# A change to a kernel

A Trainium2 kernel in raw Bass. Each change is traced through the code before it is run; then its result is given, and at the end why.

## The inputs

From the reference program:

~~~python
kernel_name = 'mk_adaln_d1_jaxref_r4_ac8eb7'
~~~

The reference program's inputs, by name, type and shape:

~~~text
L0_attn_input_tensor: float32 [8, 1024, 256]
L0_attn_Wx: float32 [512, 256]
L0_attn_Wz: float32 [512, 256]
L0_attn_conv_w: float32 [512, 1, 4]
L0_attn_conv_b: float32 [512]
L0_attn_Wb: float32 [512, 512]
L0_attn_Wc: float32 [512, 512]
L0_attn_Wdt: float32 [8, 512]
L0_attn_b_dt: float32 [8]
L0_attn_log_a: float32 [8]
L0_attn_d_param: float32 [8]
L0_attn_gn_w: float32 [512]
L0_attn_gn_b: float32 [512]
L0_attn_Wout: float32 [256, 512]
L0_ffn_attention_mask: float32 [4, 1, 1024, 1024]
L0_ffn_position_ids: int32 [4, 1024]
L0_ffn_router_w: float32 [256, 1]
L0_ffn_router_b: float32 [1]
L0_ffn_wq: float32 [256, 256]
L0_ffn_wk: float32 [256, 256]
L0_ffn_wv: float32 [256, 256]
L0_ffn_wo: float32 [256, 256]
L0_ffn_w1: float32 [256, 1024]
L0_ffn_w2: float32 [1024, 256]
L0_ffn_ln1: float32 [256]
L0_ffn_ln2: float32 [256]
L0_c: float32 [8, 256]
L0_wmod: float32 [256, 1536]
~~~

## The kernel

This version passes the check below. Parts that the changes do not touch are left out, as marked.

~~~python
from contextlib import ExitStack
import concourse.bass as bass
from concourse import mybir
from concourse.alu_op_type import AluOpType as ALU
F32 = mybir.dt.float32
BF16 = mybir.dt.bfloat16
I32 = mybir.dt.int32
U32 = mybir.dt.uint32
ACT = mybir.ActivationFunctionType
AX = mybir.AxisListType
P = 128
NB, L, D = 8, 1024, 256
MB = 4
INNER, HEADS, STATE, TAPS = 512, 8, 64, 4
T = L // P
KD, KC = D // P, INNER // P
HALF = L // 2
NG = 4
ROWS = 3 * NG
FH, HD, F = 16, 16, 1024
KSEL = L // 8
NSEL = KSEL - 1
# ... lines 23 to 27 left out
ROUND = 12582912.0
TWO_PI = (6.28125, 0.0019352436065673828, 6.35732715934e-08)
# ... lines 30 to 36 stand in the diff
def later(b):
    return not isinstance(b, int) or b > 0
class Chain:
    def __init__(self, sem, name):
        self.sem, self.name, self.k = sem, name, 0
    def __call__(self, eng, b, ins):
        ins.then_inc(self.sem, 1)
        self.k += 1
        eng.wait_ge(self.sem, at(self.sem, b, self.k))
    def end(self):
        assert self.k == CHAINS[self.name], (self.name, self.k)
        self.k = 0
class Ring:
    def __init__(self, banks, filled, drained):
        self.banks, self.filled, self.drained = banks, filled, drained
    def bank(self, q):
        return self.banks[q % 4]
    def full(self, b, q):
        return self.filled[q % 4], at(self.filled[q % 4], b, q // 4 + 1)
    def read(self, b, q):
        return self.drained[q % 4], at(self.drained[q % 4], b, q // 4 + 1)
def adaln_block(nc, x, wxT, wzT, wbT, wcT, wdtT, woT, cols, bdt, loga, mask, pos, rw, rb,
                wqkv, wo, w1, w2, lncols, cT, wmod, out):
    ctx = ExitStack()
    with ctx:
        def sb(name, shape, dt=F32):
            return ctx.enter_context(nc.sbuf_tensor(name, shape, dt))
        def chunk(c):
            return slice((c % 4) * P, (c % 4) * P + P)
        def sig(name, per=1):
            sem = ctx.enter_context(nc.semaphore(name))
            PER_BATCH[id(sem)] = per
            return sem
        mod_d = nc.dram_tensor("mod_scratch", (NB, 6 * D), F32, kind="Internal").ap()
        x1_d = nc.dram_tensor("x1_scratch", (L, D), F32, kind="Internal").ap()
        wx_s = sb("wx_s", [P, KD, INNER])
# ... lines 73 to 106 left out
        mc = sb("mc", [P, 4])
        modrow = sb("modrow", [P, 4, D])
        xr = sb("xr", [P, T, D])
        hT = sb("hT", [P, KD, L])
# ... lines 111 to 114 left out
        CT = sb("CT", [P, 2, KC, HALF])
        EC = sb("EC", [P, KC * L])
# ... lines 117 to 156 left out
        den = sb("den", [P, FH])
# ... lines 158 to 167 left out
        h2 = EC[:, 0:T * D].rearrange("p (t n) -> p t n", t=T)
        wog_s = CT[:, 0, 0:2, :].rearrange("p a n -> p (a n)").rearrange("p (k n) -> p k n", k=KC)
        rwc, cg, sg = CT[:, 1, 0, 0:D], CT[:, 1, 0, D:2 * D], CT[:, 1, 1, 0:D]
# ... lines 171 to 182 left out
        scr = EC[:, 0:2048].rearrange("p (h n) -> p h n", h=FH)
        AT = EC[:, 2048:4096].rearrange("p (h n) -> p h n", h=FH)
# ... lines 185 to 190 left out
        Pm = Mt[:, 0, :].rearrange("p (t n) -> p t n", t=T)
        mrows = Mt[:, 1, :]
# ... lines 193 to 201 stand in the diff
        junkd = Mt[:, 0, 0:2 * D].rearrange("p (a n) -> p a n", a=2)
        mcin_s = sb("mcin_s", [P, KD, NB])
        mcin = mcin_s[:, :, :]
        wmod_s = xT[:, 0:3, :].rearrange("p k n -> p (k n)")[:, 0:KD * 6 * D].rearrange("p (k n) -> p k n", k=KD)
        mod8 = CT[0:NB, 1, :, :].rearrange("p a n -> p (a n)")[:, 0:6 * D]
        sgn8, abs8 = EC[0:NB, L:L + D], EC[0:NB, L + D:L + 2 * D]
        ps = [ctx.enter_context(nc.psum_tensor(f"ps{i}", [P, 512], F32)) for i in range(8)]
# ... lines 209 to 263 left out
        hn2_ready = sig("hn2_ready", T)
        w_ready = sig("w_ready", T)
        rows2_ready = sig("folded_rows_ready")
        c0_ready = sig("router_constant_ready")
        gd_ready = sig("gated_by_dve_ready", 4)
        wcol_ready = sig("wcol_ready")
        base_ready = sig("base_ready", 4)
        x1_stored = sig("x1_stored", 64)
        base_stored = sig("base_stored", 64)
        G_ready = sig("compare_ready", T)
        P_ready = sig("onehot_ready", T)
        gidx_ready = sig("gidx_ready")
        xs_loaded = sig("xs_gathered", 16)
        m_loaded = sig("mask_gathered", 16)
# ... lines 278 to 282 left out
        fs2_ready = sig("ffn_rms2_ready")
        frr2_ready = sig("ffn_rms2_inv")
# ... lines 285 to 290 stand in the diff
        mx_ready = sig("max_ready", 4)
        prob_ready = sig("prob_ready", FH)
        hnb_ready = sig("ffn_hn2_ready")
        so_ready = sig("proc_ready")
        scattered = sig("scattered", 16)
        def ring(name, banks, jobs):
# ... lines 297 to 308 stand in the diff
        first_loads = ((bdt_s[:, :], bdt), (arow[:, :], loga.partition_broadcast(P)), (cols_s[:, :, :], cols), (wx_s[:, :, :], kp(wxT)),
# ... lines 310 to 316 left out
        def _(sp):
            sp.dma_start(mcin, cT.rearrange("(k p) n -> p k n", p=P)).then_inc(mload, 16)
            sp.dma_start(wmod_s[:, :, 0:2 * D], kp(wmod)[:, :, 0:2 * D]).then_inc(mload, 16)
            sp.dma_start(xin[:, :, :], x[0, :, :].rearrange("(t p) n -> p t n", p=P)).then_inc(x_loaded, 16)
            sp.dma_start(wmod_s[:, :, 2 * D:], kp(wmod)[:, :, 2 * D:]).then_inc(mload2, 16)
            for dst, src in first_loads:
                sp.dma_start(dst, src).then_inc(wload, 16)
            for dst, src in mixer_loads:
                sp.dma_start(dst, src).then_inc(wload2, 16)
            for dst, src in ffn_loads:
                sp.dma_start(dst, src).then_inc(fload, 16)
# ... lines 328 to 330 left out
            def loads(b):
                if later(b):
                    sp.wait_ge(so_ready, at(so_ready, b - 1, 1))
                if later(b):
                    sp.wait_ge(scattered, at(scattered, b - 1, 16))
# ... lines 336 to 340 left out
            def prefetch(b):
                sp.wait_ge(sc_filled, at(sc_filled, b, 8))
                sp.wait_ge(bt_filled, at(bt_filled, b, 4))
                sp.dma_start(xin[:, :, :], x[bass.ds(b + 1, 1), :, :].rearrange("a (t p) n -> p (a t) n", p=P)
                             ).then_inc(x_loaded, 16)
            def stores(b):
                for j in range(4):
                    rows = slice(2 * j, 2 * j + 2)
                    sp.wait_ge(x1_ready, at(x1_ready, b, j + 1))
                    sp.dma_start(x1_d[2 * j * P:2 * (j + 1) * P, :].rearrange("(t p) n -> p t n", p=P),
                                 xr[:, rows, :]).then_inc(x1_stored, 16)
                for j in range(4):
                    rows = slice(2 * j, 2 * j + 2)
                    sp.wait_ge(base_ready, at(base_ready, b, j + 1))
                    sp.dma_start(out[bass.ds(b * L + 2 * j * P, 2 * P), :].rearrange("(t p) n -> p t n", p=P),
                                 h2[:, rows, :]).then_inc(base_stored, 16)
            loads(0)
            prefetch(0)
            stores(0)
            for b in range(1, NB - 1):
                loads(b)
                prefetch(b)
                stores(b)
            loads(NB - 1)
            stores(NB - 1)
            sp.wait_ge(x1_stored, at(x1_stored, NB - 1, 64))
            sp.wait_ge(base_stored, at(base_stored, NB - 1, 64))
            sp.wait_ge(scattered, at(scattered, NB - 1, 16))
        @block.gpsimd
        def _(pool):
            g = nc.gpsimd
# ... lines 372 to 376 left out
            def ln_in(b, half):
                q, o = slice(4 * half, 4 * half + 4), 3 * half
                pool.wait_ge(var_ready, at(var_ready, b, half + 1))
                g.tensor_tensor(rstd[:, q], rstd[:, q], mhalf[:, q], ALU.pow).then_inc(rstd_ready, 1)
                pool.wait_ge(rstd_ready, at(rstd_ready, b, o + 1))
                g.tensor_tensor(mrs[:, q], mv[:, q, 0], rstd[:, q], ALU.mult).then_inc(rstd_ready, 1)
                pool.wait_ge(rstd_ready, at(rstd_ready, b, o + 2))
                g.tensor_tensor(mrs[:, q], mrs[:, q], negone[:, q], ALU.mult).then_inc(rstd_ready, 1)
            link(g.memset(ident[:, :], 0.0))
            link(g.affine_select(out=ident[:, :], in_=ident[:, :], compare_op=ALU.not_equal, fill=1.0,
                                 base=0, pattern=[[-1, P]], channel_multiplier=1))
# ... lines 388 to 391 left out
            link(g.affine_select(out=tri[:, :], in_=tri[:, :], compare_op=ALU.is_gt, fill=0.0,
                                 base=0, pattern=[[1, P]], channel_multiplier=-1))
            link(g.memset(causal[:, :, :], 0.0))
            link(g.affine_select(out=causal[:, :, :], in_=causal[:, :, :], compare_op=ALU.is_ge, fill=MASKED,
                                 base=0, pattern=[[0, 4], [1, P]], channel_multiplier=-1))
# ... lines 397 to 409 left out
            link(g.affine_select(out=upto[:, :], in_=upto[:, :], compare_op=ALU.is_ge, fill=0.0,
                                 base=0, pattern=[[1, P]], channel_multiplier=-1))
# ... lines 412 to 464 left out
            def fold_rows(b):
# ... lines 466 to 468 left out
                g.tensor_tensor(sg, modrow[:, 1, :], modrow[:, 3, :], ALU.mult).then_inc(rows2_ready, 1)
            def out_(b):
# ... lines 471 to 473 left out
                for half in range(2):
                    for k in range(2):
                        s = slice(half * HALF, (half + 1) * HALF)
                        pool.wait_ge(yn_ready, at(yn_ready, b, half * KC + k + 1))
                        g.tensor_tensor(xT[:, k, s], xT[:, k, s], zs[:, k, s], ALU.mult).then_inc(g_ready, 1)
                for j in range(4):
# ... lines 480 to 493 stand in the diff
                pool.wait_ge(gidx_ready, at(gidx_ready, b, 1))
                pool.wait_ge(x1_stored, at(x1_stored, b, 64))
                take_waits()
                g.indirect_dma_start(xs, None, x1_d[:, :], bass.IndirectOffsetOnAxis(ap=xidx[:, 0:1], axis=0)
                                     ).then_inc(xs_loaded, 16)
                g.indirect_dma_start(mrows, None, mask, bass.IndirectOffsetOnAxis(ap=midx[:, 0:1], axis=0)
                                     ).then_inc(m_loaded, 16)
# ... lines 501 to 506 stand in the diff
                                ).then_inc(after, 1)
            def scatter(b):
                pool.wait_ge(so_ready, at(so_ready, b, 1))
                pool.wait_ge(base_stored, at(base_stored, b, 64))
                take_waits()
# ... lines 512 to 526 stand in the diff
                carry_columns(b, 0, range(KC))
# ... lines 528 to 538 left out
        def _(act):
# ... lines 540 to 543 left out
            a.activation(mod8[:, 0:2 * D], ps[4][0:NB, :], ACT.Copy).then_inc(setup_act, 1)
# ... lines 545 to 547 left out
            for j in (1, 2):
                act.wait_ge(setup_pe, j + 2)
                a.activation(mod8[:, 2 * j * D:2 * (j + 1) * D], ps[4 + j][0:NB, :], ACT.Copy).then_inc(setup_act, 1)
            def ln_apply(b, half):
                act.wait_ge(rstd_ready, at(rstd_ready, b, 3 * half + 3))
# ... lines 553 to 568 stand in the diff
                    for k in range(KC):
                        s = xT[:, k, half * HALF:(half + 1) * HALF]
                        a.activation(s, s, ACT.Identity, bias=gab[:, 3, k:k + 1], scale=gab[:, 2, k:k + 1]
                                     ).then_inc(yn_ready, 1)
            def second_norm(b):
                for j in range(4):
                    act.wait_ge(mrsb_ready, at(mrsb_ready, b, j + 1))
                    for t in (2 * j, 2 * j + 1):
                        a.activation(h2[:, t, :], xr[:, t, :], ACT.Identity, bias=mrsb[:, t:t + 1],
                                     scale=rstdb[:, t:t + 1]).then_inc(hn2_ready, 1)
# ... lines 579 to 585 stand in the diff
                        ins = a.activation(xcv[:, m, o:o + HALF], bank[:, :], ACT.Copy)
                        ins.then_inc(proj.drained[q % 4], 1)
            def last_tap(b, half):
# ... lines 589 to 595 stand in the diff
            def x_silu(b, half, pair):
                for m in (2 * pair, 2 * pair + 1):
                    s = xT[:, m, half * HALF:(half + 1) * HALF]
                    act.wait_ge(conv_ready, at(conv_ready, b, half * KC + m + 1))
                    a.activation(s, s, ACT.Silu).then_inc(xT_ready, 1)
            def z_silu(b, half, pair):
                for m in (2 * pair, 2 * pair + 1):
                    q = J_Z + half * KC + m
                    act.wait_ge(*proj.full(b, q))
                    a.activation(zs[:, m, half * HALF:(half + 1) * HALF], proj.bank(q)[:, :], ACT.Silu
                                 ).then_inc(proj.drained[q % 4], 1)
            def softplus(b):
                a.preload_act_table_set("natural_log_exp_and_others")
                act.wait_ge(u_ready, at(u_ready, b, 1))
                a.activation(ue, ue, ACT.Exp, scale=-1.0).then_inc(l_ready, 1)
                act.wait_ge(l_ready, at(l_ready, b, 1))
                a.activation(ul, ue, ACT.Ln, bias=1.0).then_inc(l_ready, 1)
# ... lines 613 to 636 left out
            def scan(b, last):
# ... lines 638 to 644 left out
                def tokens(c):
# ... lines 646 to 651 left out
                    a.activation(XB[:, c % 2, 0, :], ps[6][:, :], ACT.Copy).then_inc(Xd_ready, 1)
                decay(0)
                tokens(0)
                for c in range(1, T):
                    tokens(c)
# ... lines 657 to 662 stand in the diff
                    act.wait_ge(*ffn.full(b, F_WROW + j))
                    bank = ffn.bank(F_WROW + j)
                    ins = a.activation(wrow[:, j * HALF:(j + 1) * HALF], bank[:, :], ACT.Copy)
                    ins.then_inc(ffn.drained[(F_WROW + j) % 4], 1)
            def ffn_hnT(b):
                act.wait_ge(*ffn.full(b, F_HNT))
                bank = ffn.bank(F_HNT)
                ins = a.activation(hnT_, bank[:, 0:D], ACT.Copy)
                ins.then_inc(ffn.drained[F_HNT % 4], 1)
# ... lines 672 to 678 stand in the diff
                a.activation(sc_[:, :, :], ang[:, :, :], ACT.Sin).then_inc(sin_ready, 1)
            def ffn_qT(b):
                for j, dst in ((F_QT, qT), (F_KT, kT)):
                    act.wait_ge(*ffn.full(b, j))
                    bank = ffn.bank(j)
                    ins = a.activation(dst.rearrange("p m n -> p (m n)"), bank[:, :], ACT.Copy)
                    ins.then_inc(ffn.drained[j % 4], 1)
            def ffn_softmax(b):
                for h in range(FH):
                    if h % 4 == 0:
                        act.wait_ge(mx_ready, at(mx_ready, b, h // 4 + 1))
                    a.activation(scr[:, h, 0:NSEL], scr[:, h, 0:NSEL], ACT.Exp, bias=mx[:, h:h + 1],
                                 accum_out=den[:, h:h + 1]).then_inc(prob_ready, 1)
            def ffn_AT(b):
                for j in range(4):
                    act.wait_ge(*ffn.full(b, F_AT + j))
                    bank = ffn.bank(F_AT + j)
                    ins = a.activation(AT[0:NSEL, 4 * j:4 * j + 4, :].rearrange("p t n -> p (t n)"),
# ... lines 697 to 706 stand in the diff
                ins = a.activation(hnT_, bank[:, 0:D], ACT.Copy)
                ins.then_inc(ffn.drained[F_HNBT % 4], 1)
            def ffn_gelu(b):
                for j in range(2):
                    act.wait_ge(*ffn.full(b, F_W1 + j))
                    bank = ffn.bank(F_W1 + j)
                    ins = a.activation(gT[:, 4 * j:4 * j + 4, :].rearrange("p t n -> p (t n)"), bank[:, :],
# ... lines 714 to 721 stand in the diff
                if f is None:
# ... lines 723 to 768 left out
                    ffn_gelu(f)
# ... lines 770 to 775 stand in the diff
            batch(0, None)
            for b in range(1, NB - 1):
                batch(b, b - 1)
            batch(NB - 1, NB - 2, last=True)
# ... lines 780 to 793 left out
        def _(dve):
# ... lines 795 to 802 left out
            def ln_stats(b, tiles):
                dve.wait_ge(x_loaded, at(x_loaded, b, 16))
                for t in tiles:
                    ins = v.bn_stats(st6[:, t, :], xin[:, t, :])
                    if t % 4 == 3:
# ... lines 808 to 814 stand in the diff
                q = slice(4 * half, 4 * half + 4)
# ... lines 816 to 850 left out
            def conv(b, half, m2):
                pair = (2 * m2, 2 * m2 + 1)
                for tap in range(TAPS - 1):
                    for m in pair:
# ... lines 855 to 861 left out
                        elif m == pair[1]:
                            chV(dve, b, ins)
            def conv_first_half(b):
# ... lines 865 to 871 stand in the diff
            def dt_rows(b):
                dve.wait_ge(*proj.full(b, J_DT))
                v.tensor_scalar(uq, proj.bank(J_DT)[:, 0:256], bdt_s[:, :], None, ALU.add
                                ).then_inc(proj.drained[J_DT % 4], 1)
            def dt_cols(b):
                dve.wait_ge(*proj.full(b, J_UT))
                src = proj.bank(J_UT)[:, 0:256].rearrange("p (t q r) -> p q t r", t=2, q=4)[:, :, :, 0:HEADS]
                v.tensor_copy(ut.rearrange("p (q t h) -> p q t h", q=4, t=2), src
                              ).then_inc(proj.drained[J_UT % 4], 1)
                dve.wait_ge(*proj.read(b, J_UT))
                v.scalar_tensor_tensor(ue, ut, -1.0, ut, ALU.mult, ALU.max).then_inc(u_ready, 1)
            def decay_steps(b):
                dve.wait_ge(l_ready, at(l_ready, b, 2))
                chD(dve, b, v.scalar_tensor_tensor(dtt, ut, 0.0, ul, ALU.max, ALU.add))
                v.tensor_tensor(da.rearrange("p (c h) -> p c h", c=T), dtt.rearrange("p (c h) -> p c h", c=T),
                                arow[:, :].unsqueeze(1).broadcast_to([P, T, HEADS]), ALU.mult).then_inc(da_ready, 1)
# ... lines 888 to 1069 left out
            def ffn_onehot(b):
                dve.wait_ge(G_ready, at(G_ready, b, T))
                chR(dve, b, v.tensor_tensor(rank[:, :], later_[:, :], above[:, :], ALU.subtract))
                dve.wait_ge(*ffn.full(b, F_RANK))
                v.tensor_tensor(rank[:, :], rank[:, :], ffn.bank(F_RANK)[:, 0:T], ALU.add
                                ).then_inc(ffn.drained[F_RANK % 4], 1)
                dve.wait_ge(*ffn.read(b, F_RANK))
# ... lines 1077 to 1079 left out
            def ffn_pick(b):
                v.tensor_scalar(moff[:, :], boff[:, :], float((MB - 1) * L), None, ALU.min)
                dve.wait_ge(*ffn.full(b, F_IDX))
                bank = ffn.bank(F_IDX)
                ins = v.tensor_copy(self_[:, 0:1], bank[:, 0:1])
                ins.then_inc(ffn.drained[F_IDX % 4], 1)
                dve.wait_ge(*ffn.read(b, F_IDX))
                v.tensor_copy(xidx[:, :], self_[:, 0:1])
                v.tensor_scalar(gidx[:, :], self_[:, 0:1], boff[:, :], None, ALU.add)
# ... lines 1089 to 1094 stand in the diff
                take_waits()
                chR(dve, b, v.bn_aggr(sm[:, 8:10], st1[:, :]))
# ... lines 1097 to 1110 left out
                v.tensor_scalar(hn, hs, sm[:, 3:4], None, ALU.mult).then_inc(hn_ready, 1)
# ... lines 1112 to 1132 left out
            def ffn_rope(b):
# ... lines 1134 to 1136 left out
                ins.then_inc(ffn.drained[F_QK % 4], 1)
                dve.wait_ge(*ffn.read(b, F_QK))
# ... lines 1139 to 1148 left out
                v.tensor_tensor(qkr[:, :, :, 0:HD].rearrange("p s h n -> p (s h) n"),
                                qk.rearrange("p (h n) -> p h n", n=HD),
                                rt.rearrange("p (h n) -> p h n", n=HD), ALU.add).then_inc(rope_ready, 1)
                dve.wait_ge(*ffn.full(b, F_MSEL))
# ... lines 1153 to 1162 stand in the diff
                                           ALU.mult, ALU.add).then_inc(ffn.drained[q % 4], 1)
# ... lines 1164 to 1180 stand in the diff
                bank = ffn.bank(q)
                ins = v.tensor_tensor(x1s, hs, bank[:, 0:D], ALU.add)
                ins.then_inc(ffn.drained[q % 4], 1)
# ... lines 1184 to 1188 left out
                v.tensor_scalar(hn, x1s, sm[:, 5:6], None, ALU.mult).then_inc(hnb_ready, 1)
            def ffn_end(b):
                q = F_W2
                dve.wait_ge(*ffn.full(b, q))
                bank = ffn.bank(q)
                ins = v.tensor_tensor(x1s, x1s, bank[:, 0:D], ALU.add)
                ins.then_inc(ffn.drained[q % 4], 1)
# ... lines 1196 to 1199 left out
                v.tensor_tensor(x1s, x1s, xs, ALU.add).then_inc(so_ready, 1)
                chR.end()
            def batch(b, f, last=False):
# ... lines 1203 to 1209 left out
                    ffn_onehot(f)
                conv(b, 1, 1)
# ... lines 1212 to 1219 stand in the diff
                if f is not None:
# ... lines 1221 to 1230 stand in the diff
                    ffn_x1(f)
                    ffn_end(f)
# ... lines 1233 to 1238 left out
            batch(NB - 1, NB - 2, last=True)
            f = NB - 1
            out_(f)
# ... lines 1242 to 1252 stand in the diff
        def _(pe):
            t_ = nc.tensor
            def modulation(j):
                for k in range(KD):
# ... lines 1257 to 1270 left out
            def ln_in(b, half):
                if later(b):
                    if half == 0:
                        pe.wait_ge(Eg_ready, at(Eg_ready, b - 1, 2 * T))
                    else:
# ... lines 1276 to 1282 stand in the diff
                    ins.then_inc(proj.filled[q % 4], 1)
            def project(b, q, w, m, rhs, nk, half, first=False):
                if q >= 4:
                    pe.wait_ge(*proj.read(b, q - 4))
                bank = proj.bank(q)
                for k in range(nk):
                    if first and k % 2 == 0:
                        pe.wait_ge(xT_ready, at(xT_ready, b, 4 * half + k + 2))
                    ins = t_.matmul(bank[:, :], w[:, k, m * P:(m + 1) * P],
# ... lines 1292 to 1300 stand in the diff
            def dt_proj(b):
                pe.wait_ge(xT_ready, at(xT_ready, b, 8))
                pe.wait_ge(*proj.read(b, J_DT - 4))
# ... lines 1304 to 1307 left out
                ins.then_inc(proj.filled[J_DT % 4], 1)
            def dt_cols(b):
                pe.wait_ge(*proj.read(b, J_UT - 4))
                pe.wait_ge(*proj.read(b, J_DT))
                for i in range(2):
                    ins = t_.transpose(proj.bank(J_UT)[:, i * P:(i + 1) * P], uq[:, i * P:(i + 1) * P], ident[:, :])
                ins.then_inc(proj.filled[J_UT % 4], 1)
            def decay_sums(b):
                pe.wait_ge(*proj.read(b, J_CUM - 4))
# ... lines 1317 to 1321 left out
            def bc_proj(b, half, ms):
                for m in ms:
                    project(b, J_BC[half][m], wb_s if m < KC else wc_s, m % KC, xT, KC, half, first=m == 0)
# ... lines 1325 to 1460 left out
            def ffn_turn(b, q, src):
                if q >= 4:
                    pe.wait_ge(*ffn.read(b, q - 4))
                bank = ffn.bank(q)
                for k in range(KD):
                    ins = t_.transpose(bank[:, k * P:(k + 1) * P], src[:, k * P:(k + 1) * P], ident[:, :])
                ins.then_inc(ffn.filled[q % 4], 1)
# ... lines 1468 to 1485 left out
            def ffn_qkv(b):
                pe.wait_ge(*ffn.read(b, F_HNT))
                for q, o, w in ((F_QK, 0, 2 * D), (F_V, 2 * D, D)):
# ... lines 1489 to 1494 left out
                    ins.then_inc(ffn.filled[q % 4], 1)
            def ffn_qT(b):
                pe.wait_ge(rope_ready, at(rope_ready, b, 1))
                for s in range(2):
                    if F_QT + s >= 4:
                        pe.wait_ge(*ffn.read(b, F_QT + s - 4))
                    bank = ffn.bank(F_QT + s)
                    for m in range(4):
                        ins = t_.transpose(bank[:, m * P:(m + 1) * P],
                                           qkr[:, s, 4 * m:4 * m + 4, :].rearrange("p h n -> p (h n)"), ident[:, :])
                    ins.then_inc(ffn.filled[(F_QT + s) % 4], 1)
            def ffn_scores(b):
# ... lines 1507 to 1543 stand in the diff
            def ffn_w1(b):
                pe.wait_ge(*ffn.read(b, F_HNBT))
                for j in range(2):
                    if F_W1 + j >= 4:
                        pe.wait_ge(*ffn.read(b, F_W1 + j - 4))
# ... lines 1549 to 1554 left out
                    ins.then_inc(ffn.filled[(F_W1 + j) % 4], 1)
            def ffn_w2(b):
                if F_W2 >= 4:
                    pe.wait_ge(*ffn.read(b, F_W2 - 4))
                bank = ffn.bank(F_W2)
                pe.wait_ge(*ffn.read(b, F_W1 + 1))
                for f in range(FT):
                    ins = t_.matmul(bank[:, 0:D], gT[:, f, :], w2_s[:, f, :], start=f == 0, stop=f == FT - 1)
                ins.then_inc(ffn.filled[F_W2 % 4], 1)
            def batch(b, f):
# ... lines 1565 to 1574 stand in the diff
                x_proj(b, 1, range(4))
# ... lines 1576 to 1582 left out
                if f is None:
                    pe.wait_ge(wload2, 16 * len(mixer_loads))
# ... lines 1585 to 1597 stand in the diff
                    ffn_turn(f, F_HNT, hn)
                    ffn_mask(f)
                bc_proj(b, 1, (0,))
# ... lines 1601 to 1614 left out
                bc_proj(b, 1, (5,))
                if f is not None:
# ... lines 1617 to 1627 stand in the diff
                    ffn_turn(f, F_HNBT, hn)
# ... lines 1629 to 1652 left out
            ffn_qT(f)
# ... lines 1654 to 1661 stand in the diff
            ffn_w1(f)
# ... lines 1663 to 1699 left out
~~~

## The check

Each version is built for the chip and then run in the instruction-level simulator with its race detector on. The run must end, and the outputs must be finite and agree with the reference within bounds. A version can fail by a data race, a semaphore race, a deadlock, NaN or inf, wrong values, a read of memory that it has not written, or a refusal by the build. The simulator fills memory that was never written with NaN and refuses most reads of bytes that still belong to an earlier tile.

## Change 1, to the kernel above

~~~diff
--- before.py
+++ after.py
@@ -30,7 +30,7 @@
 SD_MOD, SD_MIX, SD_ALL = 10, 12, 16
 SP_ALL = 45
 DT_FLOOR = 2.0 ** -60
-CHAINS = {"A": 4, "V": 9, "D": 7, "S": 3, "G": 20, "R": 33, "O": 8}
+CHAINS = {"A": 4, "V": 9, "D": 7, "S": 3, "G": 20, "R": 44}
 PER_BATCH = {}
 def at(sem, b, k):
     return b * PER_BATCH[id(sem)] + k
@@ -193,9 +193,10 @@
         mT = XB[:, 0, :, :].rearrange("p a b -> p (a b)").rearrange("p (t n) -> p t n", t=T)
         gT = XB[:, 1, :, :].rearrange("p a b -> p (a b)").rearrange("p (t n) -> p t n", t=FT)
         ftmp = sb("ftmp", [P, 8, D])
-        xs, hs, hn, vs, ob, x1s, hnT_, oT_ = (ftmp[:, i, :] for i in range(8))
+        xs, hs, hn, vza, vzb, x1s, hnT_, oT_ = (ftmp[:, i, :] for i in range(8))
         hnT = hnT_.rearrange("p (k n) -> p k n", k=KD)
         oT = oT_.rearrange("p (k n) -> p k n", k=KD)
+        vz = ftmp[:, 3:5, :].rearrange("p a n -> p (a n)").rearrange("p (h n) -> p h n", h=FH)
         msel = Sbd[:, 0, :]
         junk = oT_
         junkt = XB[:, 1, :, :].rearrange("p a b -> p (a b)")
@@ -285,6 +286,8 @@
         hn_ready = sig("ffn_hn_ready")
         mclamp_ready = sig("mask_clamped")
         qkz_ready = sig("rope_pad_zero")
+        vz_ready = sig("v_pad_zero")
+        pn_ready = sig("prob_normalised", 4)
         ang_ready = sig("angles_ready")
         sin_ready = sig("sin_ready")
         rope_ready = sig("rope_ready")
@@ -297,12 +300,14 @@
             return Ring(banks, [sig(f"{name}_filled{i}", len(range(i, jobs, 4))) for i in range(4)],
                         [sig(f"{name}_drained{i}", len(range(i, jobs, 4))) for i in range(4)])
         proj = ring("proj", ps[0:4], 49)
-        ffn = ring("ffn", ps[4:8], 27)
-        J_H, J_X, J_Z, J_DT, J_UT, J_CUM, J_L, J_R, J_EC = 0, 4, 12, 28, 30, 32, 37, 38, 41
+        ffn = ring("ffn", ps[4:8], 26)
+        J_Z, J_DT, J_UT, J_CUM, J_L, J_R, J_EC = 12, 28, 30, 32, 37, 38, 41
+        J_H = ((0, 1), (4, 5))
+        J_X = ((2, 3, 6, 7), (8, 9, 10, 11))
         J_BC = ((20, 21, 22, 23, 24, 25, 26, 27), (29, 31, 33, 34, 35, 36, 39, 40))
-        (F_WROW, F_RANK, F_IDX, F_HNT, F_MT, F_MSEL, F_QK, F_V, F_QT, F_KT, F_SC, F_AT, F_AV, F_OT, F_WO,
-         F_HNBT, F_W1, F_W2) = 0, 2, 3, 4, 5, 7, 8, 9, 10, 11, 12, 16, 20, 21, 22, 23, 24, 26
-        chA, chV, chD, chS, chG, chR, chO = (Chain(sig("chain" + c, CHAINS[c]), c) for c in "AVDSGRO")
+        (F_WROW, F_RANK, F_IDX, F_HNT, F_MT, F_MSEL, F_QK, F_V, F_QT, F_KT, F_SC, F_AT, F_AV, F_WO,
+         F_HNBT, F_W1, F_W2) = 0, 2, 3, 4, 5, 7, 8, 9, 10, 11, 12, 16, 20, 21, 22, 23, 25
+        chA, chV, chD, chS, chG, chR = (Chain(sig("chain" + c, CHAINS[c]), c) for c in "AVDSGR")
         block = ctx.enter_context(nc.Block())
         def kp(w):
             return w.rearrange("(k p) n -> p k n", p=P)
@@ -480,14 +485,6 @@
                     pool.wait_ge(var2_ready, at(var2_ready, b, j + 1))
                     q = slice(2 * j, 2 * j + 2)
                     g.tensor_tensor(rstdb[:, q], rstdb[:, q], mhalf[:, q], ALU.pow).then_inc(rstd2_ready, 1)
-            def base(b, j):
-                q = slice(2 * j, 2 * j + 2)
-                pool.wait_ge(hn2_ready, at(hn2_ready, b, 2 * j + 2))
-                for i, row in enumerate((cg, sg)):
-                    chO(pool, b, g.tensor_tensor(h2[:, q, :], h2[:, q, :],
-                                                 row.unsqueeze(1).broadcast_to([P, 2, D]),
-                                                 ALU.add if i else ALU.mult))
-                g.tensor_tensor(h2[:, q, :], h2[:, q, :], xr[:, q, :], ALU.add).then_inc(base_ready, 1)
             def take_waits():
                 g.tensor_tensor(spare[:, 0:1], mhalf[:, 0:1], mhalf[:, 1:2], ALU.mult)
             def gather(b):
@@ -501,6 +498,7 @@
                 g.indirect_dma_start(posi[:, :], None, pos, bass.IndirectOffsetOnAxis(ap=midx[:, 0:1], axis=0)
                                      ).then_inc(pos_loaded, 16)
                 g.memset(qkr[:, :, :, HD:2 * HD], 0.0).then_inc(qkz_ready, 1)
+                g.memset(vz[:, :, :], 0.0).then_inc(vz_ready, 1)
             def small_pow(b, before, after, col):
                 pool.wait_ge(before, at(before, b, 1))
                 g.tensor_tensor(sm[:, col + 1:col + 2], sm[:, col:col + 1], mhalf[:, 0:1], ALU.pow
@@ -512,15 +510,9 @@
                 g.indirect_dma_start(out, bass.IndirectOffsetOnAxis(ap=gidx[0:NSEL, 0:1], axis=0),
                                      x1s[0:NSEL, :], None).then_inc(scattered, 16)
             def ffn_first(b):
-                pool.wait_ge(G_ready, at(G_ready, b, T))
-                base(b, 0)
-                base(b, 1)
                 gather(b)
                 small_pow(b, fv_ready, fr_ready, 0)
                 small_pow(b, fs_ready, frr_ready, 2)
-                base(b, 2)
-                base(b, 3)
-                chO.end()
                 small_pow(b, fs2_ready, frr2_ready, 4)
             def rest(b, f, last=False):
                 carry(b, 0)
@@ -553,16 +545,13 @@
                 for t in range(4 * half, 4 * half + 4):
                     a.activation(xin[:, t, :], xin[:, t, :], ACT.Identity, bias=mrs[:, t:t + 1],
                                  scale=rstd[:, t:t + 1]).then_inc(xn_ready, 1)
-            def ln_in(b):
+            def ln_rows(b, half):
                 act.wait_ge(mc_ready, at(mc_ready, b, 1))
-                for half in range(2):
-                    for k in range(KD):
-                        q = J_H + half * KD + k
-                        act.wait_ge(*proj.full(b, q))
-                        bank = proj.bank(q)
-                        act_in = a.activation(hT[:, k, half * HALF:(half + 1) * HALF], bank[:, :], ACT.Identity,
-                                              bias=mc[:, k:k + 1], scale=mc[:, 2 + k:3 + k])
-                        act_in.then_inc(proj.drained[q % 4], 1)
+                for k in range(KD):
+                    q = J_H[half][k]
+                    act.wait_ge(*proj.full(b, q))
+                    a.activation(hT[:, k, half * HALF:(half + 1) * HALF], proj.bank(q)[:, :], ACT.Identity,
+                                 bias=mc[:, k:k + 1], scale=mc[:, 2 + k:3 + k]).then_inc(proj.drained[q % 4], 1)
             def gn_apply(b):
                 act.wait_ge(gcoef_ready, at(gcoef_ready, b, 1))
                 for half in range(2):
@@ -579,7 +568,7 @@
             def x_copies(b, tiles):
                 for half, ms in tiles:
                     for m in ms:
-                        q = J_X + half * KC + m
+                        q = J_X[half][m]
                         act.wait_ge(*proj.full(b, q))
                         bank = proj.bank(q)
                         o = TAPS - 1 + half * HALF
@@ -589,7 +578,7 @@
                 if later(b):
                     act.wait_ge(out_filled, at(out_filled, b - 1, 2 * half + 2))
                 for m in range(KC):
-                    act.wait_ge(*proj.read(b, J_X + half * KC + m))
+                    act.wait_ge(*proj.read(b, J_X[half][m]))
                     o = TAPS - 1 + half * HALF
                     a.activation(xT[:, m, half * HALF:(half + 1) * HALF], xcv[:, m, o:o + HALF], ACT.Identity,
                                  bias=cols_s[:, m, 4:5], scale=cols_s[:, m, 3:4]).then_inc(tap_ready, 1)
@@ -657,6 +646,7 @@
                     decay(c)
                 if not last:
                     ln_apply(b + 1, 0)
+                    ln_rows(b + 1, 0)
                     ln_apply(b + 1, 1)
             def ffn_wrow(b):
                 for j in range(2):
@@ -672,7 +662,10 @@
             def ffn_v(b):
                 act.wait_ge(*ffn.full(b, F_V))
                 bank = ffn.bank(F_V)
-                ins = a.activation(vs, bank[:, 0:D], ACT.Copy)
+                act.wait_ge(vz_ready, at(vz_ready, b, 1))
+                for e in range(2):
+                    ins = a.activation(vz[:, e::2, e * HD:(e + 1) * HD],
+                                       bank[:, 0:D].rearrange("p (i e n) -> p i e n", e=2, n=HD)[:, :, e, :], ACT.Copy)
                 ins.then_inc(ffn.drained[F_V % 4], 1)
             def ffn_sin(b):
                 act.wait_ge(ang_ready, at(ang_ready, b, 1))
@@ -697,10 +690,8 @@
                                        bank[0:NSEL, :], ACT.Copy)
                     ins.then_inc(ffn.drained[(F_AT + j) % 4], 1)
             def ffn_oT(b):
-                act.wait_ge(*ffn.full(b, F_OT))
-                bank = ffn.bank(F_OT)
-                ins = a.activation(oT_, bank[:, 0:D], ACT.Copy)
-                ins.then_inc(ffn.drained[F_OT % 4], 1)
+                act.wait_ge(*ffn.full(b, F_AV))
+                a.activation(oT_, ffn.bank(F_AV)[:, 0:D], ACT.Copy).then_inc(ffn.drained[F_AV % 4], 1)
             def ffn_hnbT(b):
                 act.wait_ge(*ffn.full(b, F_HNBT))
                 bank = ffn.bank(F_HNBT)
@@ -714,8 +705,9 @@
                                        ACT.Gelu_apprx_tanh)
                     ins.then_inc(ffn.drained[(F_W1 + j) % 4], 1)
             def batch(b, f, last=False):
-                ln_in(b)
-                x_copies(b, ((0, (0, 1, 2, 3)), (1, (0,))))
+                x_copies(b, ((0, (0, 1)),))
+                ln_rows(b, 1)
+                x_copies(b, ((0, (2, 3)), (1, (0,))))
                 if f is not None:
                     gn_apply(f)
                 x_copies(b, ((1, (1, 2, 3)),))
@@ -770,6 +762,7 @@
                 ec(b, 1)
                 scan(b, last)
             ln_apply(0, 0)
+            ln_rows(0, 0)
             ln_apply(0, 1)
             act.wait_ge(wload, 16 * len(first_loads))
             a.activation(arow[:, :], arow[:, :], ACT.Exp).then_inc(setup_act, 1)
@@ -808,7 +801,7 @@
                         chA(dve, b, ins)
             def mod_column(b):
                 if later(b):
-                    dve.wait_ge(*proj.read(b - 1, J_H + 3))
+                    dve.wait_ge(*proj.read(b - 1, J_H[1][1]))
                 v.tensor_copy(mc[:, :], mcol[:, :, bass.ds(b, 1)].rearrange("p a n -> p (a n)")
                               ).then_inc(mc_ready, 1)
             def ln_var(b, half):
@@ -865,7 +858,7 @@
                 if later(b):
                     dve.wait_ge(out_filled, at(out_filled, b - 1, 4))
                     dve.wait_ge(cd_filled, at(cd_filled, b - 1, 2 * T))
-                dve.wait_ge(*proj.read(b, J_X + 7))
+                dve.wait_ge(*proj.read(b, J_X[1][3]))
                 chV(dve, b, v.memset(xcv[:, :, 0:TAPS - 1], 0.0))
                 conv(b, 0, 0)
                 conv(b, 0, 1)
@@ -1089,6 +1082,13 @@
                 v.tensor_scalar(midx[:, :], self_[:, 0:1], moff[:, :], None, ALU.add).then_inc(gidx_ready, 1)
                 dve.wait_ge(gidx_ready, at(gidx_ready, b, 1))
                 chR(dve, b, v.tensor_scalar(boff[:, :], boff[:, :], float(L), None, ALU.add))
+            def base(b, j):
+                q = slice(2 * j, 2 * j + 2)
+                dve.wait_ge(hn2_ready, at(hn2_ready, b, 2 * j + 2))
+                for row, op in ((cg, ALU.mult), (sg, ALU.add)):
+                    chR(dve, b, v.tensor_tensor(h2[:, q, :], h2[:, q, :],
+                                                row.unsqueeze(1).broadcast_to([P, 2, D]), op))
+                v.tensor_tensor(h2[:, q, :], h2[:, q, :], xr[:, q, :], ALU.add).then_inc(base_ready, 1)
             def ffn_norm(b):
                 dve.wait_ge(xs_loaded, at(xs_loaded, b, 16))
                 chR(dve, b, v.bn_stats(st1[:, :], xs))
@@ -1153,10 +1153,10 @@
                 v.tensor_copy(msel, ffn.bank(F_MSEL)[:, 0:P]).then_inc(ffn.drained[F_MSEL % 4], 1)
             def ffn_scores(b):
                 dve.wait_ge(*ffn.read(b, F_MSEL))
-                dve.wait_ge(base_stored, at(base_stored, b, 64))
                 for r in range(4):
                     q, h = F_SC + r, slice(4 * r, 4 * r + 4)
                     dve.wait_ge(*ffn.full(b, q))
+                    dve.wait_ge(base_stored, at(base_stored, b, 16 * r + 16))
                     v.scalar_tensor_tensor(scr[:, h, 0:NSEL],
                                            ffn.bank(q)[:, :].rearrange("p (m n) -> p m n", m=4)[:, :, 0:NSEL],
                                            float(HD) ** -0.5, msel[:, 0:NSEL].unsqueeze(1).broadcast_to([P, 4, NSEL]),
@@ -1164,17 +1164,14 @@
                     dve.wait_ge(*ffn.read(b, q))
                     chR(dve, b, v.tensor_reduce(mx[:, h], scr[:, h, 0:NSEL], AX.X, ALU.max))
                     v.tensor_scalar(mx[:, h], mx[:, h], -1.0, None, ALU.mult).then_inc(mx_ready, 1)
-            def ffn_o(b):
-                dve.wait_ge(prob_ready, at(prob_ready, b, FH))
-                chR(dve, b, v.reciprocal(den[:, :], den[:, :]))
-                q = F_AV
-                dve.wait_ge(*ffn.full(b, q))
-                bank = ffn.bank(q)
-                ins = v.tensor_tensor(ob.rearrange("p (m r n) -> p r m n", m=4, r=4),
-                                      bank[:, 0:D].rearrange("p (m r n) -> p r m n", m=4, r=4),
-                                      den[:, :].rearrange("p (r m) -> p r m", r=4).unsqueeze(3)
-                                      .broadcast_to([P, 4, 4, HD]), ALU.mult)
-                ins.then_inc(ffn.drained[q % 4], 1)
+            def ffn_probs(b):
+                for r in range(4):
+                    h = slice(4 * r, 4 * r + 4)
+                    dve.wait_ge(prob_ready, at(prob_ready, b, 4 * r + 4))
+                    chR(dve, b, v.reciprocal(den[:, h], den[:, h]))
+                    v.tensor_tensor(scr[:, h, 0:NSEL], scr[:, h, 0:NSEL],
+                                    den[:, h].unsqueeze(2).broadcast_to([P, 4, NSEL]), ALU.mult
+                                    ).then_inc(pn_ready, 1)
             def ffn_x1(b):
                 q = F_WO
                 dve.wait_ge(*ffn.full(b, q))
@@ -1212,8 +1209,8 @@
                 chV.end()
                 if f is not None:
                     ffn_pick(f)
+                    base(f, 0)
                     ffn_norm(f)
-                if f is not None:
                     ffn_maskT(f)
                 dt_rows(b)
                 dt_cols(b)
@@ -1221,10 +1218,12 @@
                     ffn_rope(f)
                 decay_steps(b)
                 if f is not None:
+                    for j in range(1, 4):
+                        base(f, j)
                     ffn_scores(f)
                 decay_parts(b)
                 if f is not None:
-                    ffn_o(f)
+                    ffn_probs(f)
                 left_rows(b)
                 state_weights(b)
                 if f is not None:
@@ -1242,11 +1241,14 @@
             ffn_rank(f)
             ffn_onehot(f)
             ffn_pick(f)
+            base(f, 0)
             ffn_norm(f)
             ffn_maskT(f)
             ffn_rope(f)
+            for j in range(1, 4):
+                base(f, j)
             ffn_scores(f)
-            ffn_o(f)
+            ffn_probs(f)
             ffn_x1(f)
             ffn_end(f)
         @block.tensor
@@ -1276,7 +1278,9 @@
                         pe.wait_ge(Mt_ready, at(Mt_ready, b - 1, 2 * T))
                 pe.wait_ge(xn_ready, at(xn_ready, b, 4 * half + 4))
                 for k in range(KD):
-                    q = J_H + half * KD + k
+                    q = J_H[half][k]
+                    if q >= 4:
+                        pe.wait_ge(*proj.read(b, q - 4))
                     for i in range(4):
                         ins = t_.transpose(proj.bank(q)[:, i * P:(i + 1) * P],
                                            xin[:, 4 * half + i, k * P:(k + 1) * P], ident[:, :])
@@ -1292,9 +1296,9 @@
                                     rhs[:, k, half * HALF:(half + 1) * HALF], start=k == 0, stop=k == nk - 1)
                 ins.then_inc(proj.filled[q % 4], 1)
             def x_proj(b, half, ms):
-                pe.wait_ge(*proj.read(b, J_H + (2 * half + 2) - 1))
+                pe.wait_ge(*proj.read(b, J_H[half][1]))
                 for m in ms:
-                    project(b, J_X + half * KC + m, wx_s, m, hT, KD, half)
+                    project(b, J_X[half][m], wx_s, m, hT, KD, half)
             def z_proj(b, half, ms):
                 for m in ms:
                     project(b, J_Z + half * KC + m, wz_s, m, hT, KD, half)
@@ -1507,37 +1511,40 @@
                 pe.wait_ge(*ffn.read(b, F_KT))
                 for r in range(4):
                     pe.wait_ge(*ffn.read(b, F_SC + r - 4))
-                    q = slice(32 * r, 32 * r + 32)
-                    for m in range(4):
+                for m in range(4):
+                    for r in range(4):
+                        q = slice(32 * r, 32 * r + 32)
                         ins = t_.matmul(ffn.bank(F_SC + r)[:, m * P:m * P + NSEL], qT[q, m, :], kT[q, m, 0:NSEL],
                                         start=True, stop=True)
-                    ins.then_inc(ffn.filled[(F_SC + r) % 4], 1)
+                        if m == 3:
+                            ins.then_inc(ffn.filled[(F_SC + r) % 4], 1)
             def ffn_AT(b):
                 for r in range(4):
                     if F_AT + r >= 4:
                         pe.wait_ge(*ffn.read(b, F_AT + r - 4))
                     bank = ffn.bank(F_AT + r)
-                    pe.wait_ge(prob_ready, at(prob_ready, b, 4 * r + 4))
+                    pe.wait_ge(pn_ready, at(pn_ready, b, r + 1))
                     for m in range(4):
                         ins = t_.transpose(bank[0:NSEL, m * P:(m + 1) * P], scr[:, 4 * r + m, 0:NSEL], ident[:, :])
                     ins.then_inc(ffn.filled[(F_AT + r) % 4], 1)
             def ffn_av(b):
-                if F_AV >= 4:
-                    pe.wait_ge(*ffn.read(b, F_AV - 4))
+                pe.wait_ge(*ffn.read(b, F_AV - 4))
                 bank = ffn.bank(F_AV)
                 pe.wait_ge(*ffn.read(b, F_V))
                 for r in range(4):
                     pe.wait_ge(*ffn.read(b, F_AT + r))
-                    for m in range(4):
-                        o = (4 * m + r) * HD
-                        ins = t_.matmul(bank[:, o:o + HD], AT[0:NSEL, 4 * r + m, :], vs[0:NSEL, o:o + HD],
-                                        start=True, stop=True)
+                for k in range(KD):
+                    for e in range(2):
+                        for i in range(4):
+                            h = 8 * k + 2 * i + e
+                            ins = t_.matmul(bank[32 * i:32 * i + 32, k * P:(k + 1) * P], vz[0:NSEL, h, :],
+                                            AT[0:NSEL, 4 * (h % 4) + h // 4, :], start=e == 0, stop=e == 1)
                 ins.then_inc(ffn.filled[F_AV % 4], 1)
             def ffn_wo(b):
                 if F_WO >= 4:
                     pe.wait_ge(*ffn.read(b, F_WO - 4))
                 bank = ffn.bank(F_WO)
-                pe.wait_ge(*ffn.read(b, F_OT))
+                pe.wait_ge(*ffn.read(b, F_AV))
                 for k in range(KD):
                     ins = t_.matmul(bank[:, 0:D], oT[:, k, :], fwo_s[:, k, :], start=k == 0, stop=k == KD - 1)
                 ins.then_inc(ffn.filled[F_WO % 4], 1)
@@ -1565,10 +1572,11 @@
                 ln_in(b, 0)
                 if f is not None:
                     output(f, T - 1)
-                ln_in(b, 1)
                 if f is None:
                     pe.wait_ge(wload, 16 * len(first_loads))
-                x_proj(b, 0, range(3))
+                x_proj(b, 0, (0, 1))
+                ln_in(b, 1)
+                x_proj(b, 0, (2,))
                 if f is not None:
                     gn_stats(f)
                 x_proj(b, 0, (3,))
@@ -1585,13 +1593,13 @@
                     pe.wait_ge(setup_dve, SD_MIX)
                     pe.wait_ge(setup_pool, SP_ALL)
                     pe.wait_ge(setup_act, 6)
-                bc_proj(b, 0, (0, 1, 2, 3, 4))
+                bc_proj(b, 0, (0, 1, 2))
                 if f is not None:
                     ffn_rank(f)
-                bc_proj(b, 0, (5, 6))
+                bc_proj(b, 0, (3,))
                 if f is not None:
                     ffn_idx(f)
-                bc_proj(b, 0, (7,))
+                bc_proj(b, 0, (4, 5, 6, 7))
                 dt_proj(b)
                 if f is not None:
                     pe.wait_ge(hn_ready, at(hn_ready, f, 1))
@@ -1617,11 +1625,8 @@
                     ffn_av(f)
                 decay_rows(b)
                 if f is not None:
-                    pe.wait_ge(*ffn.read(f, F_AV))
-                    ffn_turn(f, F_OT, ob)
+                    ffn_wo(f)
                 bc_proj(b, 1, (6,))
-                if f is not None:
-                    ffn_wo(f)
                 bc_proj(b, 1, (7,))
                 if f is not None:
                     pe.wait_ge(hnb_ready, at(hnb_ready, f, 1))
@@ -1654,8 +1659,6 @@
             ffn_scores(f)
             ffn_AT(f)
             ffn_av(f)
-            pe.wait_ge(*ffn.read(f, F_AV))
-            ffn_turn(f, F_OT, ob)
             ffn_wo(f)
             pe.wait_ge(hnb_ready, at(hnb_ready, f, 1))
             ffn_turn(f, F_HNBT, hn)
~~~

### Trace

1. The hunks, in order.
 - `CHAINS`: R 33 to 44, O dropped.
 - `ftmp` slots 3 and 4 become `vz`, viewed `[P, 16, 32]`.
 - New semaphores `vz_ready` (1 per batch) and `pn_ready` (4 per batch).
 - `ffn` ring: 27 to 26 jobs, F_OT gone. `J_H` and `J_X` become tables.
 - Pool: `base` and the `G_ready` wait leave; a memset of `vz` joins `gather`.
 - ACT: `ln_in` becomes `ln_rows(b, half)`, with half 0 moved into the preceding scan. `ffn_v` writes `vz`, and `ffn_oT` reads F_AV.
 - DVE: `base` arrives, the `base_stored` wait is split over r, and `ffn_o` becomes `ffn_probs`.
 - PE: `ln_in` and `x_proj` renumbered and interleaved, scores looped m outer, AT waits `pn_ready`, AV writes transposed output, the OT turn is dropped, and rank/idx placement moves.

2. Chain count. `base` adds 2 `chR` calls in each of 4 calls, so 8. `ffn_o` loses 1 and `ffn_probs` adds 4. 33 + 8 - 1 + 4 = 44, which matches. O has no user left.

3. `proj` numbering. PE fills 0,1 (`ln_in` half 0), 2,3 (`x_proj` m=0,1), 4,5 (`ln_in` half 1), 6, 7, then 8..11. ACT drains 0,1 (`ln_rows(b,0)`), 2,3, 4,5, 6,7, then 8..11. Both sequences ascend. Jobs 4 and 5 reuse banks 0 and 1, and `if q >= 4: pe.wait_ge(*proj.read(b, q - 4))` guards them. `x_proj` half 1 waits read of job 5, the later of its two `hT` writes on ACT. Closed.

4. Can `ln_rows(b+1, 0)` inside the scan deadlock? It needs `mc_ready` of b+1 and PE's fill of jobs 0 and 1, which needs `xn_ready` 4 from the `ln_apply(b + 1, 0)` just before it. `mod_column(b+1)` waits only for job 5 of batch b, drained long before. The place where DVE calls `mod_column` is left out, so nothing printed shows a cycle. Overwriting `mc` is safe because job 5 is the last ACT user of it.

5. `ffn` ring. Jobs: AV 20 (bank 0), WO 21 (1), HNBT 22 (2), W1 23 and 24 (3, 0), W2 25 (1). Semaphore counts are 7, 7, 6, 6, and each job is filled and drained once. WO waits read 17 and read 20; W1 waits 22, 19 and 20; W2 waits 21 and 24. Waits for the first jobs of the next batch are left out.

6. Scores. For each m, r runs 0..3, with row tile 32r going to bank `F_SC + r`. Different row tiles do not share a bank in this loop, so the Trainium skill's PSUM page's rule that they may not access one bank at the same time is met. Jobs 8..11 are all waited first. Every matmul is `start=True, stop=True`, and the increment sits on m == 3, the last into that bank. Closed.

7. `vz` content. ACT writes `vz[:, e::2, e*16:(e+1)*16]` from head 2i+e; the other halves come from the Pool memset, ordered by `vz_ready`. The memset of batch b follows `gidx_ready` and the previous batch's scatter, which followed `so_ready` and hence W2 and AV of b-1. No NaN source and no write-after-read hazard appears.

8. AV. For k=0, e=0, i=0: h=0, lhsT is `[127, 32]`, rhs is `AT[0:127, 0, :]` `[127, 128]`, output `[32, 128]` at partitions 0..31. For k=1, e=1, i=3: h=15, AT slot 4*3+3 = 15, partitions 96..127. Output row 32i+16e+n of block k is feature 16h+n, which is what `oT[:, k, :]` wants. Is the pair e=0, e=1 broken by the other starts in this bank? The Trainium skill's PSUM page says `first_mm` clears the bank only on the quadrants written; i selects distinct quadrants, and k=1 starts after k=0 is complete. The accumulation stands.

9. Probabilities. `den` slot 4r+m belongs to `scr` slot 4r+m, both written by ACT before `prob_ready` 4r+4. `chR` waits after the reciprocal, the multiply increments `pn_ready`, and PE waits r+1. Normalising before the transpose gives the same product. Closed.

10. `base` on DVE. It reads `cg` and `sg`, written by Pool. `ffn_onehot` on DVE has already waited `G_ready` T, the same wait Pool used before its own `base`. The wait on `rows2_ready` is left out. `chR` orders multiply, add and final add. `hn2_ready` 2j+2 covers tiles 2j and 2j+1.

11. `base_stored`. `scr` and `h2` both view `EC[:, 0:2048]`. Scores round r writes columns 512r..512r+511; store j reads h2 rows 2j and 2j+1, columns 512j..512j+511. Round r must therefore follow completion of store r. The new wait is `dve.wait_ge(base_stored, at(base_stored, b, 16 * r + 16))`, where the old one waited for 64.

12. Are the four stores ordered against each other? SP runs `sp.wait_ge(base_ready, at(base_ready, b, j + 1))`, then `sp.dma_start(...)` with `.then_inc(base_stored, 16)`, for j = 0..3. Nothing waits on `base_stored` between them. DVE gives `base_ready` 2, 3 and 4 in the loop `for j in range(1, 4)` with no wait for a store in `base`. Store 0 is issued earlier, after `base(f, 0)`; DVE then waits for `xs_loaded`, rope inputs and so on, none of which depends on store 0's completion: the gather waits `x1_stored` only.

13. Batch 0 by hand. For r=1, DVE waits for 32. Stores 0..3 can all be in flight; store 0 may have posted 16, store 1 ten and store 2 six. The sum is 32, yet store 1 is still reading columns 512..1023, which round 1 overwrites. For r=0 the threshold 16 can likewise be made from parts of stores 0 and 1. Only r=3, threshold 64, needs every increment.

14. Does queue order rescue it? The Trainium skill's DMA page says completion is not FIFO per issuing engine, and that two DMAs in flight sharing one semaphore let a wait for 16·(k+1) pass before DMA k has landed. No other wait orders DVE's round r after store r. So the thresholds 16, 32 and 48 can be met by different increments. The setup loads of this kernel use separate semaphores (`mload`, `mload2`, `wload`, `wload2`, `fload`), and `x1_stored` is waited only at its full 64.

15. Remaining places. Removing Pool's `G_ready` wait is covered by `gidx_ready`, produced after `ffn_onehot`. Moving rank and idx earlier among `bc_proj` calls changes only issue order. `ffn_wo` waits F_AV read, which is the drain of the `oT_` copy.

16. Weighing. The arithmetic, ring counts and accumulation groups hold. The fault is the partial wait on a DMA semaphore shared by four unordered stores. It is structural, not a matter of rare timing to a detector that looks at which increments can satisfy a wait. The same fault implies a possible data race on `EC`, but the ambiguous wait is its root and is met first, in the first scores round. The forecast is a semaphore race.

Verdict before the run: it fails with a semaphore race (chance of passing: 12 in 100).

### Result

The version failed with a semaphore race.

~~~text
SemaphoreRace: DVE (I-4120) waits for semaphore $163 base_stored >= 16, which can be met by SP (I-89) (incremented it to 16) and also by SP (I-95) (incremented it to 64): on hardware the wait may pass after either.
~~~

## Trying a fix

Steps 12 to 14 found this: `base_stored >= 16` is round 0 of batch 0; SP's I-89 (to 16) and I-95 (to 64) fit stores 0 and 3. The repair orders the stores' increments; SP waits before each later store keep the per-round waits and need no new semaphore.

~~~diff
--- before.py
+++ after.py
@@ -358,4 +358,6 @@
                     rows = slice(2 * j, 2 * j + 2)
                     sp.wait_ge(base_ready, at(base_ready, b, j + 1))
+                    if j > 0:
+                        sp.wait_ge(base_stored, at(base_stored, b, 16 * j))
                     sp.dma_start(out[bass.ds(b * L + 2 * j * P, 2 * P), :].rearrange("(t p) n -> p t n", p=P),
                                  h2[:, rows, :]).then_inc(base_stored, 16)
~~~

Store j is now issued only after all increments of stores 0 to j-1, so any increment that round r does not count follows those it counts. The next batch's first store follows `scattered`, hence the full 64. Totals stay at 64, and SP waits only for DMAs already issued, so no cycle arises. The remaining risk is a hidden fault, likeliest in left-out guards on `CT` or `EC` now that DVE runs `base`. Chance of passing: 77 in 100.

The patched version passed the check.

The run confirms that the repaired order satisfies the simulator's detector; the patched version was not run on a chip. The patch cures the fault with more order than it needs: store r must precede round r, but with a semaphore of its own for each store the stores would need no order among themselves. Their overlap in flight is given up, while the split waits stay. The next batch's first store needs no added wait, since `loads` waits for `scattered`.

## Why change 1 failed

The deciding rule is in the Trainium skill's DMA page: completion is not FIFO per issuing engine, and DMAs in flight that share a semaphore can fill each other's count. A chip could be harmed: a wait that passes early lets scores overwrite base rows still being stored. No printed run shows that corruption. Before the change, one wait for the full count stood ahead of every round.

The trace in hindsight. The forecast was right, by the right cause. Steps 12 to 14 decided it, and the message shows the doubt already at the first round.

Step 12 has one false phrase: "the gather waits `x1_stored` only". The code also has `pool.wait_ge(gidx_ready, at(gidx_ready, b, 1))`; neither wait depends on a base store's completion, so the finding stands. Step 11 is slightly wide: `scr[:, h, 0:NSEL]` writes 127 of each head's 128 columns, so round r leaves four of its 512 columns unwritten; the overlap with store r remains.

Steps 4, 5, 7 and 10 rested partly on left-out lines: the place of `mod_column`, the waits for the `ffn` ring's first jobs of the next batch, Pool's order of scatter and memset, and the `rows2_ready` wait. The patched version keeps those parts and passed, which settles them for the simulator only. The run reported no data race on `EC`, the possibility named in step 16.

To carry over. When a wait counts only some of the DMAs that raise a semaphore, check that the increments of every other DMA are ordered after the wait, or after the increments that it counts. If an uncounted DMA can be in flight beside the counted ones before the wait has passed, the count names no particular transfer, even when one engine issued them in order.
